# A change to a kernel

A Trainium2 kernel in raw Bass. Each change is traced through the code before it is run; then its result is given, and at the end why.

## The inputs

The reference program's inputs, by name, type and shape:

~~~text
L0_attn_x: float32 [16, 512, 256]
L0_attn_Wr: float32 [256, 256]
L0_attn_Wk: float32 [256, 256]
L0_attn_Wv: float32 [256, 256]
L0_attn_Wo: float32 [256, 256]
L0_attn_W1: float32 [1024, 256]
L0_attn_b1: float32 [1024]
L0_attn_W2: float32 [256, 1024]
L0_attn_b2: float32 [256]
L0_attn_ln1_g: float32 [256]
L0_attn_ln1_b: float32 [256]
L0_attn_ln2_g: float32 [256]
L0_attn_ln2_b: float32 [256]
L0_ffn_We: float32 [8, 256, 256]
L0_ffn_be: float32 [8, 256]
L0_ffn_Wg: float32 [256, 8]
L0_ffn_bg: float32 [8]
~~~

## The kernel

This version passes the check below. Parts that the changes do not touch are left out, as marked.

~~~python
from contextlib import ExitStack
import concourse.bass as bass
from concourse import mybir
F32 = mybir.dt.float32
F32R = mybir.dt.float32r
U32 = mybir.dt.uint32
ALU = mybir.AluOpType
ACT = mybir.ActivationFunctionType
P = 128
B, T, D, F, E = 16, 512, 256, 1024, 8
STEPS = 16
N = STEPS * B
CHUNKS = T // STEPS
TILES = N // P
DK = D // P
FK = F // P
RKV_TILES = 3 * DK
EPS = 1e-5
THRESHOLD = 2.0
DECAY = 0.9
COL_H1 = RKV_TILES * B
COL_H2 = COL_H1 + FK * B
COLS = COL_H2 + DK * B
LAG_X = -2
LAG_RKV = -1
LAG_Y = 1
LAG_S = 3
LAG_Z = 5
LAG_M = 6
LAG_F = 7
LIF_BEATS = CHUNKS + 4
FIRST_STEADY = LAG_F
UNROLL = 4
STEADY_TURNS = (CHUNKS - 1 + LAG_RKV + 1 - FIRST_STEADY) // UNROLL
FIRST_DRAIN = FIRST_STEADY + UNROLL * STEADY_TURNS
LAST_FULL = CHUNKS - 1 + LAG_Y
LAST_BEAT = CHUNKS - 1 + LAG_F
C_B1, C_B2, C_G1, C_BE1 = 0, FK, FK + DK, FK + 2 * DK
C_BG = C_BE1 + DK
C_IOTA = C_BG + TILES * E
C_ID = C_IOTA + E
C_G2 = C_ID + P
C_BE2 = C_G2 + D
C_BEXP = C_BE2 + D
C_ALL = C_BEXP + D
PIECE = DK * D
PIECE0 = DK * (D + E)
W1_PIECES = DK * F // PIECE
W2_PIECES = FK * D // PIECE
PIECES = W1_PIECES + W2_PIECES + E
RAW_SLOTS = 4
ROW_HH, ROW_LH, ROW_HL = 0, 32, 64
STACK = ROW_HL + E
STEADY = dict(y=(0, 1, 2, 3, 4), z_sum=5, spikes_h1=7, fin_sum=5,
              gate=(6, 7, 8, 9, 12, 13, 14, 14, 15, 16, 18, 20), add_e0=(18, 22),
              ln1_sum=7, ln1_stats=(8, 9), ln1_aggr=10, ln1_norm=13,
              ln2_stats=(11, 12), ln2_aggr=13, ln2_scale=(16, 17), ln2_add=19,
              ln3_stats=20, ln3_aggr=21, ln3_shift=24, x3_low=30,
              fin_stats=25, fin_aggr=26, fin_shift=28)
FILL = dict(z_sum=-1, y=(-1,) * 5, spikes_h1=-1, fin_sum=-1,
            gate=(4, 5, 6, 7, 9, 10, 10, 11, 12, 13, 17, 18), add_e0=(14, 15),
            ln1_sum=2, ln1_stats=(3, 4), ln1_aggr=5, ln1_norm=9,
            ln2_stats=(0, 1), ln2_aggr=2, ln2_scale=(6, 7), ln2_add=8,
            ln3_stats=9, ln3_aggr=10, ln3_shift=16, x3_low=31,
            fin_stats=25, fin_aggr=26, fin_shift=31)
DRAIN = dict(z_sum=-1, y=(-1,) * 5, spikes_h1=-1, fin_sum=-1,
             gate=(-1, 0, 1, 2, 3, 4, 5, 6, 6, 7, 12, 13), add_e0=(11, 12),
             ln1_sum=-1, ln1_stats=(-1, -1), ln1_aggr=-1, ln1_norm=4,
             ln2_stats=(0, 1), ln2_aggr=2, ln2_scale=(2, 5), ln2_add=8,
             ln3_stats=9, ln3_aggr=10, ln3_shift=14, x3_low=26,
             fin_stats=16, fin_aggr=17, fin_shift=22)
class Beat:
    def __init__(self, k, turn=None):
        self.k, self.turn = k, turn
    @property
    def edge(self):
        return self.turn is None and (self.k < FIRST_STEADY or self.k > LAST_FULL)
    @property
    def halves(self):
        return self.turn is None and self.k < LAG_Z
    def value(self, per, lag, add=0):
        n = per * (self.k - lag) + add
        return n if self.turn is None else self.turn * (UNROLL * per) + n
    def has(self, lag):
        return self.turn is not None or 0 <= self.k - lag < CHUNKS + (lag == LAG_X)
    def lif(self):
        return self.turn is not None or 0 <= self.k < LIF_BEATS
    def chunk(self, lag):
        return self.value(1, lag)
    def slot(self, lag, slots):
        return (self.k - lag) % slots
    def fills(self, add=0):
        if self.turn is not None:
            return self.turn * (UNROLL * 8) + 8 * self.k - 4 + add
        done = lambda lag: min(max(self.k - lag, 0), CHUNKS)
        return 3 * done(LAG_RKV) + 4 * done(LAG_Y) + done(LAG_S) + add
    def w2_fills(self):
        return self.fills(-4 if self.turn is not None or Beat(self.k - 1).has(LAG_Y) else 0)
    def loads(self, lag, slots):
        n = 16 * ((self.k - lag) // slots + 1)
        return n if self.turn is None else self.turn * (16 * UNROLL // slots) + n
def some(n):
    return not isinstance(n, int) or n > 0
def build(nc, x_T, x_tok, w_rkv, w_o, w_1, w_2, w_e0, w_e, consts, out):
    with ExitStack() as ctx:
        def sb(name, shape, dt=F32):
            return ctx.enter_context(nc.sbuf_tensor(name, shape, dt))
        def sem(name):
            return ctx.enter_context(nc.semaphore(name))
# ... lines 110 to 124 left out
        U = sb("U", [P, 2, STEPS, COLS])
        V = sb("V", [P, COLS])
# ... lines 127 to 136 left out
        s1 = sb("s1", [P, FK, N], F32R)
        z = sb("z", [P, DK, N])
        xb = sb("xb", [P, TILES, D])
        w = sb("w", [P, TILES, D])
        x3 = sb("x3", [P, TILES, D])
        x3_hi, x3_lo = sb("x3_hi", [P, 2, DK, N], F32R), sb("x3_lo", [P, 2, DK, N], F32R)
        term = sb("term", [P, RAW_SLOTS, PIECE0])
        psum_terms = sb("psum_terms", [P, TILES, D])
        acc = sb("acc", [P, 2, TILES, D])
        res = sb("res", [P, TILES, D])
        logit = sb("logit", [P, TILES, E])
        top = sb("top", [P, TILES, 8])
        top_at = sb("top_at", [P, TILES, 8], U32)
        top_atf = sb("top_atf", [P, TILES, 2])
# ... lines 151 to 161 left out
        ps_proj = ctx.enter_context(nc.psum_tensor("ps_proj", [P, 2, 2, N], F32))
        ps_attn = ctx.enter_context(nc.psum_tensor("ps_attn", [P, 2, 256], F32))
        ps_zx = ctx.enter_context(nc.psum_tensor("ps_zx", [P, 2, 256], F32))
        ps_e0 = ctx.enter_context(nc.psum_tensor("ps_e0", [P, TILES, 512], F32))
        ps_e = ctx.enter_context(nc.psum_tensor("ps_e", [P, 2, TILES, D], F32))
# ... lines 167 to 176 left out
        out_stored = sem("out_stored")
# ... lines 178 to 185 left out
        ln2_steps, ln3_steps = sem("ln2_steps"), sem("ln3_steps")
        x3T_done, x3_hi_ready, x3_lo_ready = sem("x3T_done"), sem("x3_hi_ready"), sem("x3_lo_ready")
        rstd_ready = [sem(f"rstd_ready{i}") for i in range(4)]
        e0_done, expert_done = sem("e0_done"), sem("expert_done")
        gate_steps, gexp_ready = sem("gate_steps"), sem("gexp_ready")
        gateT_done, gateT_ready, bias_done = sem("gateT_done"), sem("gateT_ready"), sem("bias_done")
        e0_added, term_ready, sum_steps = sem("e0_added"), sem("term_ready"), sem("sum_steps")
        fin_steps, x3_ready, res_ready = sem("fin_steps"), sem("x3_ready"), sem("res_ready")
        dve_waited, pool_waited = sem("dve_waited"), sem("pool_waited")
        Y_STEPS, LN1_STEPS, LN2_STEPS, LN3_STEPS, GATE_STEPS, FIN_STEPS, SUM_STEPS = 7, 7, 8, 5, 17, 6, 7
        GATES_DONE = 15
        def pieces_of(p):
            if p < W1_PIECES:
                s = slice(p * PIECE, (p + 1) * PIECE)
                return w_1[:, s], w1_hi[:, s], w1_lo[:, s], PIECE
            p -= W1_PIECES
            if p < W2_PIECES:
                s = slice(p * PIECE, (p + 1) * PIECE)
                return w_2[:, s], w2_hi[:, s], w2_lo[:, s], PIECE
            p -= W2_PIECES
            if p == 0:
                return w_e0, we0_hi[:, :], we0_lo[:, :], PIECE0
            return w_e[p - 1], we_hi[:, p - 1, :], we_lo[:, p - 1, :], PIECE
        def pieces_in(k):
            per = {-1: range(0, 4), 0: range(4, 8), 1: range(8, 11), 2: range(11, 14), 3: range(14, 16)}
            return per.get(k, range(0))
        def run_beats(eng, beat):
            for k in range(LAG_X, FIRST_STEADY):
                beat(Beat(k))
            with eng.Fori(0, STEADY_TURNS) as turn:
                for u in range(UNROLL):
                    beat(Beat(FIRST_STEADY + u, turn))
            for k in range(FIRST_DRAIN, LAST_BEAT + 1):
                beat(Beat(k))
        block = ctx.enter_context(nc.Block())
        @block.sync
        def _(sp):
            def load_xt(b):
                if some(b.value(1, LAG_X + 1)):
                    sp.wait_ge(x_lo_ready, b.value(1, LAG_X + 1))
                s = b.slot(LAG_X, 2)
                sp.dma_start(xt[:, s], x_T[b.chunk(LAG_X)]).then_inc(xt_loaded[s], 16)
            def beat(b):
                if b.has(LAG_X):
                    load_xt(b)
                if b.turn is None and b.k == LAG_X:
                    for f in range(3):
                        sp.dma_start(wrkv_raw[:, f, :], w_rkv[f]).then_inc(wrkv_loaded[f], 16)
                    sp.dma_start(cst[:], consts).then_inc(consts_loaded, 16)
                    sp.dma_start(wo[:], w_o).then_inc(wo_loaded, 16)
                if b.turn is None:
                    for p in pieces_in(b.k):
                        src, _, _, n = pieces_of(p)
                        if some(p - RAW_SLOTS + 1):
                            sp.wait_ge(split_lo, p - RAW_SLOTS + 1)
                        sp.dma_start(term[:, p % RAW_SLOTS, 0:n], src).then_inc(raw_loaded[p % RAW_SLOTS], 16)
                if b.has(LAG_Y - 1):
                    if some(b.value(LN1_STEPS, LAG_Y, 1)):
                        sp.wait_ge(ln1_steps, b.value(LN1_STEPS, LAG_Y, 1))
                    sp.dma_start(xa[:], x_tok[b.chunk(LAG_Y - 1)]).then_inc(xa_loaded, 16)
                if b.has(LAG_Z - 1):
                    if some(b.value(LN2_STEPS, LAG_Z, LN2_STEPS)):
                        sp.wait_ge(ln2_steps, b.value(LN2_STEPS, LAG_Z, LN2_STEPS))
                    sp.dma_start(xb[:], x_tok[b.chunk(LAG_Z - 1)]).then_inc(xb_loaded, 16)
            run_beats(sp, beat)
        @block.tensor
        def _(pe):
            def split_product(dst, parts):
                mm, n = None, 3 * len(parts)
                i = 0
                for a_hi, a_lo, b_hi, b_lo in parts:
                    for lhs, rhs in ((a_hi, b_hi), (a_lo, b_hi), (a_hi, b_lo)):
                        mm = pe.matmul(dst, lhs, rhs, start=(i == 0), stop=(i == n - 1))
                        i += 1
                return mm
            def proj_bank(b, fill):
                if some(b.fills(fill - 1)):
                    pe.wait_ge(proj_read, b.fills(fill - 1))
                base = b.fills() if b.turn is None else 0
                return (base + fill) % 2
# ... lines 266 to 272 left out
                    def cols(k):
                        c = k * D + e * P
                        return slice(c, c + P)
# ... lines 276 to 279 left out
            def attn(b):
                pe.wait_ge(y_steps, b.value(Y_STEPS, LAG_Y, Y_STEPS))
                if some(b.value(DK, LAG_Y)):
                    pe.wait_ge(x1_ready, b.value(DK, LAG_Y))
                if some(b.value(1, LAG_M)):
                    pe.wait_ge(gateT_ready, b.value(1, LAG_M))
                for j in range(TILES):
                    for k in range(DK):
                        mm = pe.matmul(ps_attn[:, j, :], y[:, k * N + j * P:k * N + (j + 1) * P],
                                       wo[:, k, :], start=(k == 0), stop=(k == DK - 1))
                mm.then_inc(attn_done, 1)
            def transpose4(dst, src_tile, done):
                for i in range(2):
                    for j in range(2):
                        mm = pe.transpose(dst[:, i, j * P:(j + 1) * P], src_tile(i, j), ident)
                mm.then_inc(done, 1)
            def w2(b, fill):
                bank = proj_bank(b, fill)
                pe.wait_ge(s1_ready, b.value(1, LAG_S, 1))
                for e in range(DK):
                    for ft in range(FK):
                        for part, wp in enumerate((w2_hi, w2_lo)):
                            c = ft * D + e * P
                            mm = pe.matmul(ps_proj[:, bank, e, :], wp[:, c:c + P], s1[:, ft, :],
                                           start=(ft == 0 and part == 0), stop=(ft == FK - 1 and part == 1))
                mm.then_inc(proj_filled, 1)
# ... lines 306 to 308 left out
                    def cols(k, e):
                        c = k * F + (2 * f + e) * P
                        return slice(c, c + P)
# ... lines 312 to 324 left out
            def x3_tile(b, lag, k, j):
                s = b.slot(lag, 2)
                return x3_hi[:, s, k, j * P:(j + 1) * P], x3_lo[:, s, k, j * P:(j + 1) * P]
            def expert0(b):
                pe.wait_ge(x3_lo_ready, b.value(1, LAG_M, 1))
                if some(b.value(2, LAG_M)):
                    pe.wait_ge(e0_added, b.value(2, LAG_M))
                for j in range(TILES):
                    mm = split_product(ps_e0[:, j, 0:D + E],
                                       [(*x3_tile(b, LAG_M, k, j), we0_hi[:, k * (D + E):(k + 1) * (D + E)],
                                         we0_lo[:, k * (D + E):(k + 1) * (D + E)]) for k in range(DK)])
                mm.then_inc(e0_done, 1)
            def expert(b, e):
                if some(b.value(E - 1, LAG_M, e - 2)):
                    pe.wait_ge(term_ready, b.value(E - 1, LAG_M, e - 2))
                bank = (b.slot(LAG_M, 2) * (E - 1) + e - 1) % 2
                for j in range(TILES):
                    mm = split_product(ps_e[:, bank, j, :],
                                       [(*x3_tile(b, LAG_M, k, j), we_hi[:, e - 1, k * D:(k + 1) * D],
                                         we_lo[:, e - 1, k * D:(k + 1) * D]) for k in range(DK)])
                mm.then_inc(expert_done, 1)
            def gates_T(b):
                pe.wait_ge(gate_steps, b.value(GATE_STEPS, LAG_M, GATE_STEPS))
                for j in range(TILES):
                    mm = pe.transpose(ps_attn[0:STACK, j, 0:P], gate_parts[:, j, :].bitcast(F32), ident)
                mm.then_inc(gateT_done, 1)
            def biases(b):
                pe.wait_ge(gateT_ready, b.value(1, LAG_M, 1))
                if b.has(LAG_Z):
                    pe.wait_ge(x3_lo_ready, b.value(1, LAG_Z, 1))
                if b.turn is None and b.k == LAG_M:
                    pe.wait_ge(bias_lo_ready, 1)
                for j in range(TILES):
                    mm = pe.matmul(ps_zx[:, j, :], gate_T[:, j, :], bias_stack[:], start=True, stop=True)
                mm.then_inc(bias_done, 1)
            def z_T(b):
                pe.wait_ge(z_ready, b.value(2, LAG_Z, 2))
                if b.has(LAG_F):
                    pe.wait_ge(fin_steps, b.value(FIN_STEPS, LAG_F, 1))
                transpose4(ps_zx, lambda j, k: z[:, k, j * P:(j + 1) * P], zT_done)
            def beat(b):
                edge = b.edge
                if b.has(LAG_Z) and edge and b.k < FIRST_STEADY:
                    z_T(b)
                if b.has(LAG_M) and b.k > LAG_M:
                    expert0(b)
                if b.has(LAG_Z) and edge and b.k > FIRST_STEADY:
                    z_T(b)
                if b.has(LAG_RKV) and not edge:
                    rkv(b, 0)
                if b.has(LAG_Y):
                    if b.turn is None and b.k == LAG_Y:
                        pe.wait_ge(wo_loaded, 16)
                        pe.wait_ge(consts_loaded, 16)
                    attn(b)
                if b.has(LAG_Z) and not edge:
                    z_T(b)
                if b.has(LAG_M) and b.k == LAG_M:
                    pe.wait_ge(split_lo, PIECES)
                    expert0(b)
                fill = 0
                if b.has(LAG_RKV):
                    for f in range(3):
                        if f or edge:
                            rkv(b, f)
                    fill += 3
                if b.has(LAG_S):
                    if b.turn is None and b.k == LAG_S:
                        pe.wait_ge(split_lo, W1_PIECES + W2_PIECES)
                    w2(b, fill)
                    fill += 1
                if b.has(LAG_Y):
                    pe.wait_ge(ln1_steps, b.value(LN1_STEPS, LAG_Y, LN1_STEPS))
                    transpose4(ps_attn, lambda k, j: x1n[:, j, k * P:(k + 1) * P], x1T_done)
                if b.has(LAG_M):
                    for e in (1, 2, 3):
                        expert(b, e)
                if b.has(LAG_Y):
                    if b.turn is None and b.k == LAG_Y:
                        pe.wait_ge(split_lo, W1_PIECES)
                    w1(b, fill)
                if b.has(LAG_M):
                    expert(b, 4)
                if b.has(LAG_Z):
                    pe.wait_ge(x3_ready, b.value(1, LAG_Z, 1))
                    transpose4(ps_zx, lambda k, j: x3[:, j, k * P:(k + 1) * P], x3T_done)
                if b.has(LAG_M):
                    gates_T(b)
                    for e in (5, 6, 7):
                        expert(b, e)
                    biases(b)
            run_beats(pe, beat)
        @block.scalar
        def _(act):
            def copy(out_, in_):
                return nc.scalar.activation(out_, in_, ACT.Identity)
            def to_lif(b, fill, col, tiles, bias):
# ... lines 422 to 425 left out
                if bias is None:
                    v = dst[:, :, col:col + tiles * B].rearrange("p t (g b) -> p g t b", b=B)
                    copy(v, ps_proj[:, bank, 0:tiles, :].rearrange("p g (t b) -> p g t b", b=B)).then_inc(proj_read, 1)
                    return
                for e in range(tiles):
                    last = nc.scalar.activation(dst[:, :, col + e * B:col + (e + 1) * B],
                                                ps_proj[:, bank, e, :].rearrange("p (t b) -> p t b", b=B),
                                                ACT.Identity, bias=cst[:, bias + e:bias + e + 1])
                last.then_inc(proj_read, 1)
            def read_x1(b):
                slot = b.slot(LAG_Y, 4)
# ... lines 437 to 443 left out
                        read_expert(b, 1)
                    for dst, done in ((x1_hi[:], x1_hi_ready), (x1[:, slot], x1_ready)):
                        nc.scalar.activation(dst[:, k, :], ps_attn[:, k, :], ACT.Identity,
                                             bias=cst[:, C_BE1 + k:C_BE1 + k + 1],
                                             scale=cst[:, C_G1 + k:C_G1 + k + 1]).then_inc(done, 1)
            def read_expert(b, e):
                slot = (e - 1) % RAW_SLOTS
                act.wait_ge(expert_done, b.value(E - 1, LAG_M, e))
                if e < RAW_SLOTS:
                    if some(b.value(SUM_STEPS, LAG_F, 1)):
                        act.wait_ge(sum_steps, b.value(SUM_STEPS, LAG_F, e + RAW_SLOTS - 1))
                elif e > RAW_SLOTS:
                    act.wait_ge(sum_steps, b.value(SUM_STEPS, LAG_M, max(e - RAW_SLOTS - 1, 1)))
                if e == 1:
                    act.wait_ge(gate_steps, b.value(GATE_STEPS, LAG_M, GATES_DONE))
                bank = (b.slot(LAG_M, 2) * (E - 1) + e - 1) % 2
                for j in range(TILES):
                    last = nc.scalar.activation(term[:, slot, j * D:(j + 1) * D], ps_e[:, bank, j, :],
                                                ACT.Identity, scale=gate[:, b.slot(LAG_M, 2), j, e:e + 1])
                last.then_inc(term_ready, 1)
            def split_x(b):
                act.wait_ge(xt_loaded[b.slot(LAG_X, 2)], b.loads(LAG_X, 2))
                if b.has(LAG_RKV):
                    act.wait_ge(proj_filled, b.fills(3))
                copy(x_hi[:], xt[:, b.slot(LAG_X, 2)]).then_inc(x_hi_ready, 1)
            def normalised(ln, dst, src):
                for j in range(TILES):
                    last = nc.scalar.activation(dst[:, j, :], src[:, j, :], ACT.Identity,
                                                bias=shift[ln][:, j:j + 1], scale=rstd[ln][:, j:j + 1])
                return last
            def norm_x3(b):
                act.wait_ge(ln3_steps, b.value(LN3_STEPS, LAG_Z, LN3_STEPS))
                if b.has(LAG_M):
                    act.wait_ge(e0_added, b.value(2, LAG_M, 2))
                if some(b.value(1, LAG_Z)):
                    act.wait_ge(x3T_done, b.value(1, LAG_Z))
                normalised(2, x3, w).then_inc(x3_ready, 1)
            def beat(b):
# ... lines 482 to 484 left out
                if b.has(LAG_RKV):
                    if b.has(LAG_Y):
                        act.wait_ge(y_steps, b.value(Y_STEPS, LAG_Y, Y_STEPS))
                    for f in range(3):
                        to_lif(b, f, 2 * f * B, 2, None)
                    fill += 3
                if b.has(LAG_M):
                    act.wait_ge(gate_steps, b.value(GATE_STEPS, LAG_M, 7))
                    nc.scalar.activation(gexp[:], gdiff[:], ACT.Exp).then_inc(gexp_ready, 1)
                if b.has(LAG_S):
# ... lines 495 to 523 left out
                if b.has(LAG_Z):
                    act.wait_ge(x3T_done, b.value(1, LAG_Z, 1))
                    if some(b.value(E - 1, LAG_Z + 2, E - 1)):
                        act.wait_ge(expert_done, b.value(E - 1, LAG_Z + 2, E - 1))
                    copy(x3_hi[:, b.slot(LAG_Z, 2)], ps_zx[:]).then_inc(x3_hi_ready, 1)
                if b.has(LAG_M):
                    act.wait_ge(gateT_done, b.value(1, LAG_M, 1))
# ... lines 531 to 542 left out
                if b.has(LAG_F):
                    act.wait_ge(fin_steps, b.value(FIN_STEPS, LAG_F, FIN_STEPS))
                    normalised(3, res, res).then_inc(res_ready, 1)
                    act.wait_ge(res_ready, b.value(1, LAG_F, 1))
                    act.dma_start(out[b.chunk(LAG_F)], res[:]).then_inc(out_stored, 16)
                if b.turn is None:
                    for p in pieces_in(b.k):
                        _, hi, _, n = pieces_of(p)
                        act.wait_ge(raw_loaded[p % RAW_SLOTS], 16 * (p // RAW_SLOTS + 1))
                        copy(hi, term[:, p % RAW_SLOTS, 0:n]).then_inc(split_hi, 1)
            run_beats(act, beat)
            act.wait_ge(out_stored, 16 * CHUNKS)
        @block.vector
        def _(dve):
            v = nc.vector
            def spikes_view(slot, tile, tiles):
                return U[:, slot, :, tile * B:(tile + tiles) * B]
# ... lines 560 to 563 left out
                def membrane(t):
                    if some(before + 2 * t):
                        dve.wait_ge(done, before + 2 * t)
                    v.scalar_tensor_tensor(out=U[:, s, t, c0:c1], in0=V[:, c0:c1], scalar=0.5,
                                           in1=U[:, s, t, c0:c1], op0=ALU.mult, op1=ALU.add).then_inc(done, 1)
                def reset(t):
                    dve.wait_ge(done, before + 2 * t + 1)
                    u = U[:, s, t, c0:c1]
                    v.scalar_tensor_tensor(out=V[:, c0:c1], in0=u, scalar=THRESHOLD, in1=u,
                                           op0=ALU.is_lt, op1=ALU.mult).then_inc(done, 1)
                return membrane, reset
            def after(sem_, per, lag, b, n):
                dve.wait_ge(sem_, b.value(per, lag, n))
            def plain(b):
                if b.turn is not None:
                    dve.sem_inc(dve_waited, 1)
            def z_sum(b, k):
                if k == 0:
                    if some(b.value(1, LAG_Z)):
                        dve.wait_ge(zT_done, b.value(1, LAG_Z))
                    dve.wait_ge(x1_ready, b.value(DK, LAG_Z, DK))
                s2 = U[:, (b.k - 1) % 2, :, COL_H2 + k * B:COL_H2 + (k + 1) * B]
                v.scalar_tensor_tensor(out=z[:, k, :].rearrange("p (t b) -> p t b", b=B), in0=s2,
                                       scalar=THRESHOLD,
                                       in1=x1[:, b.slot(LAG_Z, 4), k, :].rearrange("p (t b) -> p t b", b=B),
                                       op0=ALU.is_ge, op1=ALU.add).then_inc(z_ready, 1)
# ... lines 590 to 619 left out
            def bn_stats(ln, j, src, steps):
                v.bn_stats(stats[ln][:, j, :], src).then_inc(steps, 1)
            def bn_aggr(b, ln, steps, per, lag, done):
                after(steps, per, lag, b, done)
                plain(b)
                for j in range(TILES):
                    v.bn_aggr(mv[ln][:, j, :], stats[ln][:, j, :]).then_inc(steps, 1)
            def normalise(b, ln, dst, src, steps, lag):
                dve.wait_ge(rstd_ready[ln], b.value(2, lag, 2))
                for j in range(TILES):
                    v.tensor_scalar(dst[:, j, :], src[:, j, :], mv[ln][:, j, 0:1], rstd[ln][:, j:j + 1],
                                    ALU.subtract, ALU.mult).then_inc(steps, 1)
            def mean_shift(b, ln, steps, lag):
                dve.wait_ge(rstd_ready[ln], b.value(2, lag, 2))
                v.scalar_tensor_tensor(out=shift[ln][:], in0=mv[ln][:, :, 0], scalar=-1.0, in1=rstd[ln][:],
                                       op0=ALU.mult, op1=ALU.mult).then_inc(steps, 1)
            def ln1_sum(b):
                dve.wait_ge(attn_done, b.value(1, LAG_Y, 1))
                dve.wait_ge(xa_loaded, b.value(16, LAG_Y, 16))
                if some(b.value(1, LAG_Y)):
                    dve.wait_ge(x1T_done, b.value(1, LAG_Y))
                v.tensor_tensor(x1n[:], xa[:], ps_attn[:], ALU.add).then_inc(ln1_steps, 1)
            def ln2_scale(b, j):
                if j == 0 and some(b.value(1, LAG_Z)):
                    dve.wait_ge(x3_ready, b.value(1, LAG_Z))
                v.scalar_tensor_tensor(out=w[:, j, :], in0=ps_zx[:, j, :], scalar=mv[1][:, j, 0:1],
                                       in1=ln2_gain, op0=ALU.subtract, op1=ALU.mult).then_inc(ln2_steps, 1)
            def ln2_add(b, j):
                v.scalar_tensor_tensor(out=w[:, j, :], in0=w[:, j, :], scalar=rstd[1][:, j:j + 1],
                                       in1=xb[:, j, :], op0=ALU.mult, op1=ALU.add).then_inc(ln2_steps, 1)
            def x3_low(b):
                dve.wait_ge(x3_hi_ready, b.value(1, LAG_Z, 1))
                s = b.slot(LAG_Z, 2)
                if some(b.value(E - 1, LAG_Z + 2, E - 1)):
                    dve.wait_ge(expert_done, b.value(E - 1, LAG_Z + 2, E - 1))
                v.tensor_tensor(x3_lo[:, s], ps_zx[:], x3_hi[:, s].bitcast(F32),
                                ALU.subtract).then_inc(x3_lo_ready, 1)
            def gate_stage(b, step):
                gslot = b.slot(LAG_M, 2)
                chain = lambda n: after(gate_steps, GATE_STEPS, LAG_M, b, n)
                if step == 0:
                    dve.wait_ge(e0_done, b.value(1, LAG_M, 1))
                    v.tensor_tensor(logit[:], ps_e0[:, :, D:D + E],
                                    cst[:, C_BG:C_BG + TILES * E].rearrange("p (j e) -> p j e", e=E),
                                    ALU.add).then_inc(gate_steps, 1)
                if step == 1:
                    chain(1)
                    plain(b)
                    for j in range(TILES):
                        v.max(top[:, j, :], logit[:, j, :]).then_inc(gate_steps, 1)
                if step == 2:
                    chain(3)
# ... lines 672 to 680 left out
                if step == 4:
                    dve.wait_ge(gexp_ready, b.value(1, LAG_M, 1))
                    v.tensor_scalar(gden[:], gexp[:], 1.0, None, ALU.add).then_inc(gate_steps, 1)
                if step == 5:
                    chain(8)
# ... lines 686 to 689 left out
                if step in (7, 8):
                    chain(10)
                    if step == 7:
                        if some(b.value(E - 1, LAG_M + 2, E - 1)):
                            dve.wait_ge(term_ready, b.value(E - 1, LAG_M + 2, E - 1))
                        if some(b.value(1, LAG_M + 2, 1)):
                            dve.wait_ge(gateT_done, b.value(1, LAG_M + 2, 1))
# ... lines 697 to 700 left out
                if step == 9:
                    chain(14)
                    v.tensor_tensor(gate[:, gslot], gate[:, gslot], gate_b[:], ALU.add).then_inc(gate_steps, 1)
                if step == 10:
                    chain(GATES_DONE)
                    if some(b.value(1, LAG_M)):
                        dve.wait_ge(gateT_done, b.value(1, LAG_M))
                    for row in (ROW_HH, ROW_HL):
                        last = v.tensor_copy(gate_parts[:, :, row:row + E], gate[:, gslot])
                    last.then_inc(gate_steps, 1)
                if step == 11:
                    chain(GATES_DONE + 1)
                    v.tensor_tensor(gate_parts[:, :, ROW_LH:ROW_LH + E], gate[:, gslot],
                                    gate_parts[:, :, 0:E].bitcast(F32), ALU.subtract).then_inc(gate_steps, 1)
            def add_e0(b, j):
                if j == 0:
                    dve.wait_ge(gate_steps, b.value(GATE_STEPS, LAG_M, GATES_DONE))
                    if some(b.value(SUM_STEPS, LAG_M + 1)):
                        dve.wait_ge(sum_steps, b.value(SUM_STEPS, LAG_M + 1))
                v.scalar_tensor_tensor(out=acc[:, b.slot(LAG_M, 2), j, :], in0=ps_e0[:, j, 0:D],
                                       scalar=gate[:, b.slot(LAG_M, 2), j, 0:1], in1=x3[:, j, :],
                                       op0=ALU.mult, op1=ALU.add).then_inc(e0_added, 1)
            def fin_stage(b, step):
                chain = lambda n: after(fin_steps, FIN_STEPS, LAG_F, b, n)
                if step == 0:
                    dve.wait_ge(bias_done, b.value(1, LAG_F, 1))
                    dve.wait_ge(e0_added, b.value(2, LAG_F, 2))
                    v.tensor_tensor(acc[:, b.slot(LAG_F, 2)], acc[:, b.slot(LAG_F, 2)], ps_zx[:], ALU.add).then_inc(fin_steps, 1)
                if step == 1:
                    dve.wait_ge(sum_steps, b.value(SUM_STEPS, LAG_F, SUM_STEPS))
                    for j in range(TILES):
                        bn_stats(3, j, res[:, j, :], fin_steps)
                if step == 2:
                    bn_aggr(b, 3, fin_steps, FIN_STEPS, LAG_F, 3)
                if step == 3:
                    mean_shift(b, 3, fin_steps, LAG_F)
            def side(b, slot):
                at = STEADY if not b.edge else FILL if b.k < FIRST_STEADY else DRAIN
                if b.has(LAG_Z):
                    if slot == at["z_sum"]:
                        z_sum(b, 0)
                        z_sum(b, 1)
# ... lines 743 to 793 left out
                    for j in range(TILES):
                        if slot == at["add_e0"][j]:
                            add_e0(b, j)
                if b.has(LAG_Z) and slot == at["ln3_shift"]:
                    mean_shift(b, 2, ln3_steps, LAG_Z)
                if b.has(LAG_F):
                    if slot == at["fin_stats"]:
                        fin_stage(b, 1)
                    if slot == at["fin_aggr"]:
                        fin_stage(b, 2)
                if b.has(LAG_Z) and slot == at["x3_low"]:
                    x3_low(b)
                if b.has(LAG_F) and slot == at["fin_shift"]:
                    fin_stage(b, 3)
            def lif_columns(b):
                if b.turn is not None:
                    return 0, COLS
                has = [0 <= b.k - lag < CHUNKS for lag in (0, 2, 4)]
                edges = [0, COL_H1, COL_H2, COLS]
                return edges[has.index(True)], edges[3 - has[::-1].index(True)]
            def spikes_h1(b):
                if some(b.w2_fills()):
                    dve.wait_ge(proj_filled, b.w2_fills())
                v.tensor_scalar(s1[:].rearrange("p f (t b) -> p t f b", b=B),
                                U[:, (b.k - 1) % 2, :, COL_H1:COL_H2].rearrange("p t (f b) -> p t f b", b=B),
                                THRESHOLD, None, ALU.is_ge).then_inc(s1_ready, 1)
            def beat(b):
                if 0 < b.k <= LIF_BEATS:
                    dve.wait_ge(lif, b.value(2 * STEPS, 0))
                side(b, -1)
                if b.lif():
                    c0, c1 = lif_columns(b)
                    if some(b.fills()):
                        dve.wait_ge(proj_read, b.fills())
                    mid = (c0 + c1) // 2 if b.halves else c0
                    membrane, reset = lif_part(b, mid, c1, False)
                    if b.halves:
                        membrane_half, reset_half = lif_part(b, c0, mid, True)
                    for t in range(STEPS):
                        if b.halves:
                            membrane_half(t)
                        membrane(t)
                        side(b, 2 * t)
                        if b.halves:
                            reset_half(t)
                        reset(t)
                        side(b, 2 * t + 1)
                else:
                    for slot in range(2 * STEPS):
                        side(b, slot)
# ... lines 844 to 860 left out
        def _(pool):
            g = nc.gpsimd
            def plain(b):
                if b.turn is not None:
                    pool.sem_inc(pool_waited, 1)
            def reciprocal_std(b, ln, steps, per, lag, done):
                pool.wait_ge(steps, b.value(per, lag, done))
                plain(b)
                g.tensor_scalar(veps[ln][:], mv[ln][:, :, 1], EPS, None, ALU.add).then_inc(rstd_ready[ln], 1)
                pool.wait_ge(rstd_ready[ln], b.value(2, lag, 1))
                g.tensor_tensor(rstd[ln][:], veps[ln][:], neg_half[:], ALU.pow).then_inc(rstd_ready[ln], 1)
            def split_x(b):
                pool.wait_ge(x_hi_ready, b.value(1, LAG_X, 1))
                g.tensor_tensor(x_lo[:], xt[:, b.slot(LAG_X, 2)], x_hi[:].bitcast(F32),
                                ALU.subtract).then_inc(x_lo_ready, 1)
            def add_term(b, lag, e):
                pool.wait_ge(term_ready, b.value(E - 1, lag, e))
                if e == 2:
                    if some(b.value(SUM_STEPS, lag)):
                        pool.wait_ge(sum_steps, b.value(SUM_STEPS, lag))
                    first = term[:, 0, 0:PIECE]
                else:
                    pool.wait_ge(sum_steps, b.value(SUM_STEPS, lag, e - 2))
                    first = psum_terms[:].rearrange("p j d -> p (j d)")
                g.tensor_tensor(psum_terms[:].rearrange("p j d -> p (j d)"), first,
                                term[:, (e - 1) % RAW_SLOTS, 0:PIECE], ALU.add).then_inc(sum_steps, 1)
            def add_all(b):
                pool.wait_ge(sum_steps, b.value(SUM_STEPS, LAG_F, SUM_STEPS - 1))
                pool.wait_ge(fin_steps, b.value(FIN_STEPS, LAG_F, 1))
                if some(b.value(16, LAG_F)):
                    pool.wait_ge(out_stored, b.value(16, LAG_F))
                g.tensor_tensor(res[:], acc[:, b.slot(LAG_F, 2)], psum_terms[:], ALU.add).then_inc(sum_steps, 1)
            def add_bias(b):
                if b.turn is None:
                    pool.wait_ge(consts_loaded, 16)
                pool.wait_ge(xb_loaded, b.value(16, LAG_Z, 16))
                for j in range(TILES):
                    last = g.tensor_tensor(xb[:, j, :], xb[:, j, :], ln2_bias, ALU.add)
                last.then_inc(xb_ready, 1)
            def split_x1(b):
                for k in range(DK):
                    pool.wait_ge(x1_ready, b.value(DK, LAG_Y, k + 1))
                    g.tensor_tensor(x1_lo[:, k, :], x1[:, b.slot(LAG_Y, 4), k, :], x1_hi[:, k, :].bitcast(F32),
                                    ALU.subtract).then_inc(x1_lo_ready, 1)
            def beat(b):
                has_y, has_z, has_m, has_f = (b.has(lag) for lag in (LAG_Y, LAG_Z, LAG_M, LAG_F))
                if b.edge:
                    if has_z:
                        add_bias(b)
                    if has_f:
                        for e in (4, 5, 6, 7):
                            add_term(b, LAG_F, e)
                else:
                    add_bias(b)
                    add_term(b, LAG_F, 4)
                if has_y:
                    reciprocal_std(b, 0, ln1_steps, LN1_STEPS, LAG_Y, 5)
                if has_z:
                    reciprocal_std(b, 1, ln2_steps, LN2_STEPS, LAG_Z, 4)
                if b.edge:
                    if has_y:
                        split_x1(b)
                    if has_f:
                        add_all(b)
                else:
                    add_term(b, LAG_F, 5)
                    add_term(b, LAG_F, 6)
                    split_x1(b)
                    add_term(b, LAG_F, 7)
                    add_all(b)
                if has_z:
                    reciprocal_std(b, 2, ln3_steps, LN3_STEPS, LAG_Z, 4)
                if not b.edge:
                    add_term(b, LAG_M, 2)
                if has_f:
                    reciprocal_std(b, 3, fin_steps, FIN_STEPS, LAG_F, 5)
                if has_m:
                    if b.edge:
                        add_term(b, LAG_M, 2)
                    add_term(b, LAG_M, 3)
                if b.has(LAG_X):
                    split_x(b)
                if b.turn is None:
                    for p in pieces_in(b.k):
                        _, hi, lo, n = pieces_of(p)
                        pool.wait_ge(split_hi, p + 1)
                        g.tensor_tensor(lo, term[:, p % RAW_SLOTS, 0:n], hi.bitcast(F32),
                                        ALU.subtract).then_inc(split_lo, 1)
            g.memset(neg_half[:], -0.5).then_inc(pool_set, 1)
            pool.wait_ge(pool_set, 1)
            run_beats(pool, beat)
def kernel(**inputs):
# ... lines 953 to 968 left out
        wide(np.arange(E, dtype=np.float32)), np.eye(P, dtype=np.float32),
# ... lines 970 to 984 left out
    for name in arrays:
        arrays[name] = np.ascontiguousarray(arrays[name])
        args.append(nc.dram_tensor(name, arrays[name].shape, F32, kind="ExternalInput").ap())
    out = nc.dram_tensor("out", (CHUNKS, P, TILES, D), F32, kind="ExternalOutput").ap()
# ... lines 989 to 993 left out
~~~

## The check

Each version is built for the chip and then run in the instruction-level simulator with its race detector on. The run must end, and the outputs must be finite and agree with the reference within bounds. A version can fail by a data race, a semaphore race, a deadlock, NaN or inf, wrong values, a read of memory that it has not written, or a refusal by the build. The simulator fills memory that was never written with NaN and refuses most reads of bytes that still belong to an earlier tile.

## Change 1, to the kernel above

~~~diff
--- before.py
+++ after.py
@@ -49,6 +49,7 @@
 W2_PIECES = FK * D // PIECE
 PIECES = W1_PIECES + W2_PIECES + E
 RAW_SLOTS = 4
+TERM_SLOTS = E - 2
 ROW_HH, ROW_LH, ROW_HL = 0, 32, 64
 STACK = ROW_HL + E
 STEADY = dict(y=(0, 1, 2, 3, 4), z_sum=5, spikes_h1=7, fin_sum=5,
@@ -56,19 +57,19 @@
               ln1_sum=7, ln1_stats=(8, 9), ln1_aggr=10, ln1_norm=13,
               ln2_stats=(11, 12), ln2_aggr=13, ln2_scale=(16, 17), ln2_add=19,
               ln3_stats=20, ln3_aggr=21, ln3_shift=24, x3_low=30,
-              fin_stats=25, fin_aggr=26, fin_shift=28)
+              fin_add=24, fin_stats=25, fin_aggr=26, fin_shift=28)
 FILL = dict(z_sum=-1, y=(-1,) * 5, spikes_h1=-1, fin_sum=-1,
             gate=(4, 5, 6, 7, 9, 10, 10, 11, 12, 13, 17, 18), add_e0=(14, 15),
             ln1_sum=2, ln1_stats=(3, 4), ln1_aggr=5, ln1_norm=9,
             ln2_stats=(0, 1), ln2_aggr=2, ln2_scale=(6, 7), ln2_add=8,
             ln3_stats=9, ln3_aggr=10, ln3_shift=16, x3_low=31,
-            fin_stats=25, fin_aggr=26, fin_shift=31)
+            fin_add=24, fin_stats=25, fin_aggr=26, fin_shift=31)
 DRAIN = dict(z_sum=-1, y=(-1,) * 5, spikes_h1=-1, fin_sum=-1,
              gate=(-1, 0, 1, 2, 3, 4, 5, 6, 6, 7, 12, 13), add_e0=(11, 12),
              ln1_sum=-1, ln1_stats=(-1, -1), ln1_aggr=-1, ln1_norm=4,
              ln2_stats=(0, 1), ln2_aggr=2, ln2_scale=(2, 5), ln2_add=8,
              ln3_stats=9, ln3_aggr=10, ln3_shift=14, x3_low=26,
-             fin_stats=16, fin_aggr=17, fin_shift=22)
+             fin_add=15, fin_stats=16, fin_aggr=17, fin_shift=22)
 class Beat:
     def __init__(self, k, turn=None):
         self.k, self.turn = k, turn
@@ -140,8 +141,8 @@
         w = sb("w", [P, TILES, D])
         x3 = sb("x3", [P, TILES, D])
         x3_hi, x3_lo = sb("x3_hi", [P, 2, DK, N], F32R), sb("x3_lo", [P, 2, DK, N], F32R)
-        term = sb("term", [P, RAW_SLOTS, PIECE0])
-        psum_terms = sb("psum_terms", [P, TILES, D])
+        term = sb("term", [P, TERM_SLOTS, PIECE0])
+        odd_sum = sb("odd_sum", [P, 2, TILES, D])
         acc = sb("acc", [P, 2, TILES, D])
         res = sb("res", [P, TILES, D])
         logit = sb("logit", [P, TILES, E])
@@ -189,10 +190,12 @@
         e0_done, expert_done = sem("e0_done"), sem("expert_done")
         gate_steps, gexp_ready = sem("gate_steps"), sem("gexp_ready")
         gateT_done, gateT_ready, bias_done = sem("gateT_done"), sem("gateT_ready"), sem("bias_done")
-        e0_added, term_ready, sum_steps = sem("e0_added"), sem("term_ready"), sem("sum_steps")
+        e0_added, term_ready = sem("e0_added"), sem("term_ready")
+        even_added, odd_added = sem("even_added"), sem("odd_added")
         fin_steps, x3_ready, res_ready = sem("fin_steps"), sem("x3_ready"), sem("res_ready")
         dve_waited, pool_waited = sem("dve_waited"), sem("pool_waited")
-        Y_STEPS, LN1_STEPS, LN2_STEPS, LN3_STEPS, GATE_STEPS, FIN_STEPS, SUM_STEPS = 7, 7, 8, 5, 17, 6, 7
+        Y_STEPS, LN1_STEPS, LN2_STEPS, LN3_STEPS, GATE_STEPS, FIN_STEPS = 7, 7, 8, 5, 17, 7
+        ADDED = 16 * (E // 2 - 1)
         GATES_DONE = 15
         def pieces_of(p):
             if p < W1_PIECES:
@@ -447,18 +450,20 @@
                                              bias=cst[:, C_BE1 + k:C_BE1 + k + 1],
                                              scale=cst[:, C_G1 + k:C_G1 + k + 1]).then_inc(done, 1)
             def read_expert(b, e):
-                slot = (e - 1) % RAW_SLOTS
                 act.wait_ge(expert_done, b.value(E - 1, LAG_M, e))
-                if e < RAW_SLOTS:
-                    if some(b.value(SUM_STEPS, LAG_F, 1)):
-                        act.wait_ge(sum_steps, b.value(SUM_STEPS, LAG_F, e + RAW_SLOTS - 1))
-                elif e > RAW_SLOTS:
-                    act.wait_ge(sum_steps, b.value(SUM_STEPS, LAG_M, max(e - RAW_SLOTS - 1, 1)))
+                if e == 1:
+                    dst = odd_sum[:, b.slot(LAG_M, 2)].rearrange("p j d -> p (j d)")
+                    if some(b.value(FIN_STEPS, LAG_M + 1)):
+                        act.wait_ge(fin_steps, b.value(FIN_STEPS, LAG_M + 1))
+                else:
+                    dst = term[:, e - 2, 0:PIECE]
+                    if some(b.value(ADDED, LAG_M + 1, 16 * (e // 2))):
+                        act.wait_ge(odd_added if e % 2 else even_added, b.value(ADDED, LAG_M + 1, 16 * (e // 2)))
                 if e == 1:
                     act.wait_ge(gate_steps, b.value(GATE_STEPS, LAG_M, GATES_DONE))
                 bank = (b.slot(LAG_M, 2) * (E - 1) + e - 1) % 2
                 for j in range(TILES):
-                    last = nc.scalar.activation(term[:, slot, j * D:(j + 1) * D], ps_e[:, bank, j, :],
+                    last = nc.scalar.activation(dst[:, j * D:(j + 1) * D], ps_e[:, bank, j, :],
                                                 ACT.Identity, scale=gate[:, b.slot(LAG_M, 2), j, e:e + 1])
                 last.then_inc(term_ready, 1)
             def split_x(b):
@@ -715,8 +720,8 @@
             def add_e0(b, j):
                 if j == 0:
                     dve.wait_ge(gate_steps, b.value(GATE_STEPS, LAG_M, GATES_DONE))
-                    if some(b.value(SUM_STEPS, LAG_M + 1)):
-                        dve.wait_ge(sum_steps, b.value(SUM_STEPS, LAG_M + 1))
+                    if some(b.value(FIN_STEPS, LAG_M + 1)):
+                        dve.wait_ge(fin_steps, b.value(FIN_STEPS, LAG_M + 1))
                 v.scalar_tensor_tensor(out=acc[:, b.slot(LAG_M, 2), j, :], in0=ps_e0[:, j, 0:D],
                                        scalar=gate[:, b.slot(LAG_M, 2), j, 0:1], in1=x3[:, j, :],
                                        op0=ALU.mult, op1=ALU.add).then_inc(e0_added, 1)
@@ -724,15 +729,23 @@
                 chain = lambda n: after(fin_steps, FIN_STEPS, LAG_F, b, n)
                 if step == 0:
                     dve.wait_ge(bias_done, b.value(1, LAG_F, 1))
-                    dve.wait_ge(e0_added, b.value(2, LAG_F, 2))
-                    v.tensor_tensor(acc[:, b.slot(LAG_F, 2)], acc[:, b.slot(LAG_F, 2)], ps_zx[:], ALU.add).then_inc(fin_steps, 1)
+                    dve.wait_ge(term_ready, b.value(E - 1, LAG_F, E - 1))
+                    last_term = term[:, E - 3, 0:PIECE].rearrange("p (j d) -> p j d", j=TILES)
+                    v.tensor_tensor(last_term, last_term, ps_zx[:], ALU.add).then_inc(fin_steps, 1)
                 if step == 1:
-                    dve.wait_ge(sum_steps, b.value(SUM_STEPS, LAG_F, SUM_STEPS))
+                    dve.wait_ge(even_added, b.value(ADDED, LAG_F, ADDED))
+                    dve.wait_ge(odd_added, b.value(ADDED, LAG_F, ADDED))
+                    if some(b.value(16, LAG_F)):
+                        dve.wait_ge(out_stored, b.value(16, LAG_F))
+                    v.tensor_tensor(res[:], acc[:, b.slot(LAG_F, 2)], odd_sum[:, b.slot(LAG_F, 2)],
+                                    ALU.add).then_inc(fin_steps, 1)
+                if step == 2:
+                    chain(2)
                     for j in range(TILES):
                         bn_stats(3, j, res[:, j, :], fin_steps)
-                if step == 2:
-                    bn_aggr(b, 3, fin_steps, FIN_STEPS, LAG_F, 3)
                 if step == 3:
+                    bn_aggr(b, 3, fin_steps, FIN_STEPS, LAG_F, 4)
+                if step == 4:
                     mean_shift(b, 3, fin_steps, LAG_F)
             def side(b, slot):
                 at = STEADY if not b.edge else FILL if b.k < FIRST_STEADY else DRAIN
@@ -797,14 +810,16 @@
                 if b.has(LAG_Z) and slot == at["ln3_shift"]:
                     mean_shift(b, 2, ln3_steps, LAG_Z)
                 if b.has(LAG_F):
+                    if slot == at["fin_add"]:
+                        fin_stage(b, 1)
                     if slot == at["fin_stats"]:
-                        fin_stage(b, 1)
+                        fin_stage(b, 2)
                     if slot == at["fin_aggr"]:
-                        fin_stage(b, 2)
+                        fin_stage(b, 3)
                 if b.has(LAG_Z) and slot == at["x3_low"]:
                     x3_low(b)
                 if b.has(LAG_F) and slot == at["fin_shift"]:
-                    fin_stage(b, 3)
+                    fin_stage(b, 4)
             def lif_columns(b):
                 if b.turn is not None:
                     return 0, COLS
@@ -873,23 +888,24 @@
                 pool.wait_ge(x_hi_ready, b.value(1, LAG_X, 1))
                 g.tensor_tensor(x_lo[:], xt[:, b.slot(LAG_X, 2)], x_hi[:].bitcast(F32),
                                 ALU.subtract).then_inc(x_lo_ready, 1)
-            def add_term(b, lag, e):
+            def add_even(b, lag, e):
                 pool.wait_ge(term_ready, b.value(E - 1, lag, e))
                 if e == 2:
-                    if some(b.value(SUM_STEPS, lag)):
-                        pool.wait_ge(sum_steps, b.value(SUM_STEPS, lag))
-                    first = term[:, 0, 0:PIECE]
-                else:
-                    pool.wait_ge(sum_steps, b.value(SUM_STEPS, lag, e - 2))
-                    first = psum_terms[:].rearrange("p j d -> p (j d)")
-                g.tensor_tensor(psum_terms[:].rearrange("p j d -> p (j d)"), first,
-                                term[:, (e - 1) % RAW_SLOTS, 0:PIECE], ALU.add).then_inc(sum_steps, 1)
-            def add_all(b):
-                pool.wait_ge(sum_steps, b.value(SUM_STEPS, LAG_F, SUM_STEPS - 1))
-                pool.wait_ge(fin_steps, b.value(FIN_STEPS, LAG_F, 1))
-                if some(b.value(16, LAG_F)):
-                    pool.wait_ge(out_stored, b.value(16, LAG_F))
-                g.tensor_tensor(res[:], acc[:, b.slot(LAG_F, 2)], psum_terms[:], ALU.add).then_inc(sum_steps, 1)
+                    pool.wait_ge(e0_added, b.value(2, lag, 2))
+                if some(b.value(ADDED, lag, 16 * (e // 2 - 1))):
+                    pool.wait_ge(even_added, b.value(ADDED, lag, 16 * (e // 2 - 1)))
+                plain(b)
+                g.dma_start(acc[:, b.slot(lag, 2)].rearrange("p j d -> p (j d)"), term[:, e - 2, 0:PIECE],
+                            accum_op=ALU.add).then_inc(even_added, 16)
+            def add_odd(b, lag, e):
+                pool.wait_ge(term_ready, b.value(E - 1, lag, e))
+                if some(b.value(ADDED, lag, 16 * (e // 2 - 1))):
+                    pool.wait_ge(odd_added, b.value(ADDED, lag, 16 * (e // 2 - 1)))
+                if e == E - 1:
+                    pool.wait_ge(fin_steps, b.value(FIN_STEPS, lag, 1))
+                plain(b)
+                g.dma_start(odd_sum[:, b.slot(lag, 2)].rearrange("p j d -> p (j d)"), term[:, e - 2, 0:PIECE],
+                            accum_op=ALU.add).then_inc(odd_added, 16)
             def add_bias(b):
                 if b.turn is None:
                     pool.wait_ge(consts_loaded, 16)
@@ -904,40 +920,29 @@
                                     ALU.subtract).then_inc(x1_lo_ready, 1)
             def beat(b):
                 has_y, has_z, has_m, has_f = (b.has(lag) for lag in (LAG_Y, LAG_Z, LAG_M, LAG_F))
-                if b.edge:
-                    if has_z:
-                        add_bias(b)
-                    if has_f:
-                        for e in (4, 5, 6, 7):
-                            add_term(b, LAG_F, e)
-                else:
+                if has_f:
+                    add_even(b, LAG_F, 4)
+                    add_odd(b, LAG_F, 5)
+                if has_z:
                     add_bias(b)
-                    add_term(b, LAG_F, 4)
                 if has_y:
                     reciprocal_std(b, 0, ln1_steps, LN1_STEPS, LAG_Y, 5)
+                if has_f:
+                    add_even(b, LAG_F, 6)
                 if has_z:
                     reciprocal_std(b, 1, ln2_steps, LN2_STEPS, LAG_Z, 4)
-                if b.edge:
-                    if has_y:
-                        split_x1(b)
-                    if has_f:
-                        add_all(b)
-                else:
-                    add_term(b, LAG_F, 5)
-                    add_term(b, LAG_F, 6)
+                if has_f:
+                    add_odd(b, LAG_F, 7)
+                if has_y:
                     split_x1(b)
-                    add_term(b, LAG_F, 7)
-                    add_all(b)
                 if has_z:
                     reciprocal_std(b, 2, ln3_steps, LN3_STEPS, LAG_Z, 4)
-                if not b.edge:
-                    add_term(b, LAG_M, 2)
+                if has_m:
+                    add_even(b, LAG_M, 2)
                 if has_f:
-                    reciprocal_std(b, 3, fin_steps, FIN_STEPS, LAG_F, 5)
+                    reciprocal_std(b, 3, fin_steps, FIN_STEPS, LAG_F, 6)
                 if has_m:
-                    if b.edge:
-                        add_term(b, LAG_M, 2)
-                    add_term(b, LAG_M, 3)
+                    add_odd(b, LAG_M, 3)
                 if b.has(LAG_X):
                     split_x(b)
                 if b.turn is None:
~~~

### Trace

1. The diff in order.
- Constants: `TERM_SLOTS = E - 2` = 6; a `fin_add` slot of 24/24/15 in STEADY/FILL/DRAIN.
- Buffers: `term` goes from 4 to 6 slots; `psum_terms` becomes `odd_sum` [P,2,2,256].
- Semaphores: `sum_steps` becomes `even_added` and `odd_added`; FIN_STEPS is 7; ADDED = 16*3 = 48.
- `read_expert`: expert 1 goes to `odd_sum`, expert e to `term[:, e-2]`; its waits are new.
- `add_e0`: its wait moves to `fin_steps`.
- `fin_stage`: five steps; step 0 adds `ps_zx` into term slot 5, step 1 forms `res` on the Vector engine.
- `side`: the `fin_stage` steps are renumbered.
- Pool: `add_term` becomes accumulating DMAs `add_even`/`add_odd` and `add_all` goes; the beat order is new.

2. Shapes and space. PIECE = 2*256 = 512 and PIECE0 = 528. Slot 5 is `term[:, E - 3, 0:PIECE]`, viewed as [P,2,256], the shape of `ps_zx`. `term` grows by 2*528*4 = 4224 bytes and `odd_sum` by 2048 over `psum_terms`, so 6272 bytes per partition. Several allocations lie in left-out lines, so no total can be formed; a space refusal stays a residual risk. One semaphore is added net.

3. Is the new DMA legal? `g.dma_start(acc..., term..., accum_op=ALU.add)` is issued from GpSimd, F32 to F32, SBUF to SBUF, 128 partitions, 512 contiguous elements, and names each destination element once. The Trainium skill's DMA page ties accumulate to GpSimd, and warns that nothing holds the destination between its read and its write. Every other access to `acc` and `odd_sum` therefore needs a full-count wait.

4. The even chain. Beat 6, chunk 0: e=2 waits `term_ready >= 2` and `e0_added >= 2`; its even wait is 0 and skipped; the count goes to 16. Beat 7: e=4 waits even 16 and reaches 32; e=6 waits 32 and reaches 48. Then e=2 of chunk 1 waits `term_ready >= 9`, `e0_added >= 4` and `value(48, LAG_M, 0)` = 48. Beat 20, e=2 of chunk 14: 48*14 = 672, all of chunk 13. Beat 38, chunk 31: e=6 waits 48*31+32 and reaches 1536. One even DMA is in flight at a time, so partial increments of two DMAs never mix.

5. The odd chain. e=3 waits `term_ready` 3 of its chunk, hence expert 1's write to `odd_sum`, earlier on ACT. It also waits 48*(k-6), everything earlier. e=5 waits +16 and e=7 waits +32, again one in flight. `acc` slots are (k-6)%2 in the M beat and (k-7)%2 in the next, the same slot; UNROLL 4 keeps the parity.

6. Reuse of term slots by ACT: can ACT overwrite a slot that a DMA still reads? The wait is `value(ADDED, LAG_M + 1, 16 * (e // 2))` on the matching semaphore. At beat 8, e=2 waits even 64 (chunk 1's e=2), e=3 waits odd 64, e=4/5 wait 80, e=6/7 wait 96. Each is exactly the DMA that reads slot e-2 of the previous chunk. At beat 6 the values are -32, -16 and 0, all skipped. The startup raw loads use slots 0 to 3, and their last readers are Pool's splits. `pe.wait_ge(split_lo, PIECES)` before the first `expert0`, followed by `expert_done`, closes that. Slots 4 and 5 have no startup user.

7. Slot 5 has a third user. Fin step 0 waits `term_ready` 7*(k-7)+7, so expert 7 is written; it adds the biases in place and raises `fin_steps` to 7*(k-7)+1. `add_odd` with e=7 waits that value through `if e == E - 1`. The next ACT write waits odd 48 of that chunk. The read of `ps_zx` still follows `bias_done`, and `z_T` still waits on fin step 0. Only one tensor input is in PSUM.

8. `acc` and `odd_sum` reuse. The writer of chunk c waits `fin_steps >= 7*(k-7)`, which covers chunks through c-2. Fin step 1 of c-2 had waited for both full counts and read both buffers. At beat 8 the wait is 7, chunk 0 finished, and slot 0 is free for chunk 2. Expert 1 writes `odd_sum` before any accumulate on it, and `add_e0` writes `acc` before e=2, so no accumulate lands on unwritten bytes.

9. Fin counts: step 0 gives 1, `res` gives 2, two `bn_stats` give 4, two `bn_aggr` give 6, the shift gives 7. The waits are chain(2), bn_aggr 4 and Pool's reciprocal 6, so all match. `res` waits `out_stored >= 16*(k-7)`, i.e. every earlier store; at beat 7 in the loop this is 0 at turn 0. ACT's in-place normalisation waits all 7, and the store waits `res_ready`.

10. Does the new Pool order close a cycle in a steady beat? The order is even4, odd5, bias, rstd0, even6, rstd1, odd7, split_x1, rstd2, even2, rstd3, odd3. rstd0 needs DVE slot 10, rstd1 slot 13, odd7 needs fin step 0 (`fin_sum` slot 5; its call is left out). `fin_add` at slot 24 therefore needs only Pool work fed by slots up to 13. rstd2 needs slot 21 and feeds slot 24. even2 needs `add_e0` at 18 and 22 and ACT's expert 2, then rstd3 needs slot 26 and feeds slot 28. ACT's expert 2 waits on `expert_done` and on the previous chunk's e=2, issued a beat earlier. ACT's experts 6 and 7 wait on even6 and odd7, which depend on none of ACT's expert reads of this beat.

11. Drain order, where even2 now precedes rstd3. even2 needs `add_e0` at slots 11 and 12 and expert 2; `fin_shift` is slot 22. Gate step 9 is at slot 7, before that. Pool's rstd1 needs slot 2 and comes after even6, which needs only earlier DMAs and terms of the previous beat. `fin_add` at 15 follows odd7. Expert 2's exact place in ACT's beat is left out, but its printed waits (`expert_done`, `even_added`) need nothing from slot 22 on. Beats 31 and 32 are not edges and use STEADY; beat 38 has only F, where e=4 to 7 and the fin steps run without M.

12. ACT's expert 1 now waits for fin steps of beat k-1, whose shift is DVE slot 28 or 22. That shift needs Pool's rstd3 of beat k-1, which needs expert 2 of beat k-1, earlier on ACT. No cycle forms. In beat 6 the wait is -7 and in beat 7 it is 0.

13. Values: `acc` holds x3 + gated expert 0 + experts 2, 4, 6; `odd_sum` holds 1, 3, 5 and 7 plus bias. Their sum is the old total in another FP32 order, which rounding bounds should admit.

14. Forecast. No printed fault was found. The riskiest access is the accumulate of e=7 from term slot 5 into `odd_sum`. It is closed by the `fin_steps` +1 wait before it, by `odd_added` in fin step 1, and by the same count ahead of ACT's next expert 7. Residual risk lies in the unseen SBUF total and the left-out lines of ACT's beat.

Verdict before the run: it passes the check (chance of passing: 80 in 100).

### Result

The version passed the check. It also gave the right result on a Trainium2 chip.

## Why change 1 passed

A near version failed with a semaphore race:

~~~text
SemaphoreRace: DVE (I-6203) waits for semaphore $157 even_added >= 48, which can be met by Pool (I-8303) (incremented it to 48) and also by Pool (I-8346) (incremented it to 64): on hardware the wait may pass after either.
~~~

From that version to this one:

~~~diff
--- before.py
+++ after.py
@@ -893,5 +893,5 @@
                 if e == 2:
                     pool.wait_ge(e0_added, b.value(2, lag, 2))
-                else:
+                if some(b.value(ADDED, lag, 16 * (e // 2 - 1))):
                     pool.wait_ge(even_added, b.value(ADDED, lag, 16 * (e // 2 - 1)))
                 plain(b)
@@ -900,5 +900,5 @@
             def add_odd(b, lag, e):
                 pool.wait_ge(term_ready, b.value(E - 1, lag, e))
-                if e > 3:
+                if some(b.value(ADDED, lag, 16 * (e // 2 - 1))):
                     pool.wait_ge(odd_added, b.value(ADDED, lag, 16 * (e // 2 - 1)))
                 if e == E - 1:
~~~

The easiest place to break is the meeting of two chunks on one DMA counter. In beat 7 Pool issues e=6 of chunk 0, which takes `even_added` from 32 to 48, and later e=2 of chunk 1, which takes it to 64. Pool's issue order does not order their completions. The line that keeps it right is the wait guarded by `if some(b.value(ADDED, lag, 16 * (e // 2 - 1))):`. For e=2 of chunk 1 it waits for 48, so all of chunk 0's even accumulates have landed before another DMA may increment the counter.

The near version had `else:` there, so e=2 took the `term_ready` and `e0_added` waits but none on `even_added`. Its run reported that DVE's wait for `even_added >= 48`, in fin step 1, could be met by the increment to 48 and by the one to 64. The message states that rule. The Trainium skill's DMA page gives the reason: up to 16 engines finish independently, so increments of two DMAs sharing a semaphore can fill one count. The `even_added` wait by itself then did not show that e=6 had finished adding into `acc`.

`if e > 3:` likewise gave e=3 no wait on `odd_added`, but the message names only the even pair. In Pool's beat e=3 comes after `reciprocal_std(b, 3, ...)`, whose wait on `fin_steps` follows fin step 1 and so the full odd count of the previous chunk; the new odd wait makes that order explicit. The first chunk has value 0 and needs no wait. The buffers are covered by the full counts in fin step 1 and by the `fin_steps` waits before the next writers.

The trace in hindsight. Step 4 decided it: e=2 of chunk 1 waits for 48, and "One even DMA is in flight at a time, so partial increments of two DMAs never mix." That is what the near version's message turns on. Step 5 gives the odd chain the same reason, which the message does not test.

Steps 7, 10, 11 and 12 rested partly on left-out lines: where `fin_sum` calls step 0, and the order of ACT's beat. The pass settles the doubts on the SBUF total, on those orders and on the rounding bounds of step 13 for the check. The right result on the chip is a separate observation of one run's outcome.

To carry over. When compute additions that shared a step counter become DMAs incrementing one semaphore by 16, check that the first DMA of each chunk is also ordered after the full count of the previous chunk or after the waits for that count, not only the later ones within a chunk.
